# A change to a kernel

A Trainium2 kernel in raw Bass. Each change is traced through the code before it is run; then its result is given, and at the end why.

## The inputs

The reference program's inputs, by name, type and shape:

~~~text
x: float32 [8, 512, 1024]
ctx_512: float32 [8, 512, 256]
L0_ffn_select_weight: float32 [8, 1024, 8]
L0_ffn_select_mean_diff: float32 [8, 1024]
L0_ffn_imp_center: float32 [8]
L0_ffn_imp_slope: float32 [8]
L0_ffn_lora_update: float32 [8, 1024, 8]
L0_ffn_lora_degen: float32 [8, 1024, 8]
L0_ffn_bias_w: float32 [8, 1024]
L0_ffn_debias_w: float32 [8, 1024]
~~~

## The kernel

This version passes the check below. Parts that the changes do not touch are left out, as marked.

~~~python
import concourse.bass as bass
from concourse import mybir
from contextlib import ExitStack
def xattn_ffn(nc: bass.Bass, x, ctx_in, sel_w, sel_mu, imp_center, imp_slope, lora_up, lora_dn,
              bias_w, debias_w, out):
    f32, f16 = mybir.dt.float32, mybir.dt.float16
    ALU = mybir.AluOpType
    ACT = mybir.ActivationFunctionType
    AX = mybir.AxisListType
    P = 128
    B, S, E = x.shape
    CE = ctx_in.shape[2]
    D = 32
    KV = CE // D
    G = E // D // KV
    ST = S // P
    CB = CE // P
    NX, _, NS = sel_w.shape
    EC = E // P
    UNITS = B * KV
    TILES = B * ST
    EPS = 1e-5
    UP = 16.0
    EXP_SCALE = 1.0 / (UP * UP * D ** 0.5)
    SHIFT_UNIT = 4096.0
    NP3 = 3 * D
    STACK = NP3 + 1
    NE = NX * NS
    WC = 2 * NE + NX
    ONE_ROW = 96
    assert NE + NX <= ONE_ROW and G * D == P and S == 512 and NE + NX <= P
    q_scr = nc.dram_tensor("q_split", [B, 2, KV, P, S], f16, kind="Internal").ap()
    k_scr = nc.dram_tensor("k_split", [B, 2, CB, P, S], f16, kind="Internal").ap()
    o_scr = nc.dram_tensor("attended", [B, S, G, KV, D], f32, kind="Internal").ap()
    def wait(eng, sem, count):
        if not isinstance(count, int) or count > 0:
            eng.wait_ge(sem, count)
    with ExitStack() as keep:
        sem = lambda name: keep.enter_context(nc.semaphore(name))
        ident = keep.enter_context(nc.sbuf_tensor("ident", [P, P], f32))
        ones = keep.enter_context(nc.sbuf_tensor("ones", [P, P], f32))
        power = keep.enter_context(nc.sbuf_tensor("power", [P, 1], f32))
        consts_set, ident_set = sem("consts_set"), sem("ident_set")
        SLOTS = 4
        q_stack = keep.enter_context(nc.sbuf_tensor("q_stack", [STACK, SLOTS, G, S], f16))
        k_stack = keep.enter_context(nc.sbuf_tensor("k_stack", [STACK, SLOTS, S], f16))
        q_high = keep.enter_context(nc.sbuf_tensor("q_high", [P, SLOTS, S], f16))
        k_high = keep.enter_context(nc.sbuf_tensor("k_high", [P, SLOTS, S], f16))
        s_in = [sem(f"s_in{i}") for i in range(SLOTS)]
        m_in = [sem(f"m_in{i}") for i in range(SLOTS)]
        rows_set = sem("rows_set")
        def load_unit(sp, u):
            b, h, slot = u // KV, u % KV, u % SLOTS
            c, rows = h * D // P, slice(h * D % P, h * D % P + D)
            sp.dma_start(q_high[:, slot], q_scr[b, 0, h]).then_inc(m_in[slot], 16)
            for g in range(G):
                sp.dma_start(k_high[g * D:(g + 1) * D, slot], k_scr[b, 0, c, rows]).then_inc(m_in[slot], 16)
            for row, part in enumerate((0, 0, 1)):
                sp.dma_start(q_stack[row * D:(row + 1) * D, slot],
                             q_scr[b, part, h].rearrange("(g d) s -> d g s", d=D)).then_inc(s_in[slot], 16)
            for row, part in enumerate((0, 1, 0)):
                sp.dma_start(k_stack[row * D:(row + 1) * D, slot], k_scr[b, part, c, rows]).then_inc(s_in[slot], 16)
        xa0 = keep.enter_context(nc.sbuf_tensor("xa0", [P, ST, E], f32))
        at0 = keep.enter_context(nc.sbuf_tensor("at0", [P, ST, E], f32))
        GROUPS = 3
# ... lines 66 to 68 left out
        kb = lambda name, shape: keep.enter_context(nc.sbuf_tensor(name, shape, f32))
# ... lines 70 to 85 left out
        with ExitStack() as own:
            sb = lambda name, shape, dt: own.enter_context(nc.sbuf_tensor(name, shape, dt))
# ... lines 88 to 96 left out
            q_ps = own.enter_context(nc.psum_tensor("q_ps", [P, 2, KV, P], f32))
            k_ps = own.enter_context(nc.psum_tensor("k_ps", [P, 2, 4, P], f32))
# ... lines 99 to 102 left out
            turned, high_done, low_done = sem("turned"), sem("high_done"), sem("low_done")
            block = own.enter_context(nc.Block())
            def batches(eng, body):
                body(0, False)
                with eng.Fori(1, B - 1) as b:
                    body(b, False)
                body(B - 1, True)
            @block.sync
            def _(sp):
                def load(b, t):
                    n = ST * b + t
                    wait(sp, xn_done, n - ST + 1)
                    wait(sp, turned, n - ST + 1)
                    sp.dma_start(xin[:, t, :], x[bass.ds(b, 1), t * P:(t + 1) * P, :]
                                 .rearrange("o p e -> (o p) e")).then_inc(x_in[t], 16)
                    sp.dma_start(cin[:, t, :], ctx_in[bass.ds(b, 1), t * P:(t + 1) * P, :]
                                 .rearrange("o p e -> (o p) e")).then_inc(x_in[t], 16)
                def store(b, pair):
                    n = ST * b + 2 * pair
                    wait(sp, low_done, 2 * n + 4)
                    cols = slice(2 * pair * P, (2 * pair + 2) * P)
                    sp.dma_start(q_scr[bass.ds(b, 1), :, :, :, cols].rearrange("o l h p s -> p (o l h) s"),
                                 q_parts[:, pair].rearrange("p l h s -> p (l h) s")
                                 ).then_inc(split_out[pair], 16)
                    sp.dma_start(k_scr[bass.ds(b, 1), :, :, :, cols].rearrange("o l h p s -> p (o l h) s"),
                                 k_parts[:, pair].rearrange("p l h s -> p (l h) s")
                                 ).then_inc(split_out[pair], 16)
                def body(b, last):
                    for t in range(ST):
                        if not last:
                            load(b + 1, t)
                        elif t == 0:
                            for pair in range(2):
                                sp.wait_ge(split_out[pair], 32)
                            for u in range(SLOTS):
                                load_unit(sp, u)
                        if t % 2 == 1:
                            store(b, t // 2)
                for t in range(ST):
                    load(0, t)
                for dst, src in ((sel_sb, sel_w), (upd_sb, lora_up), (deg_sb, lora_dn)):
                    sp.dma_start(dst[:].rearrange("p n c s -> p n (c s)"),
                                 src.rearrange("n (p c) s -> p n (c s)", c=EC)).then_inc(w_in, 16)
                sp.dma_start(mu_sb[:], sel_mu.rearrange("n (p c) -> p n c", c=EC)).then_inc(w_in, 16)
                sp.dma_start(deb_sb[:], debias_w.rearrange("n (p c) -> p n c", c=EC)).then_inc(w_in, 16)
                sp.wait_ge(zeroed, 3)
                sp.dma_start(down[NE:NE + NX, :], bias_w).then_inc(w_in, 16)
                sp.dma_start(c_part[0:1, WC:WC + NX], imp_center.rearrange("(o n) -> o n", o=1)).then_inc(w_in, 16)
                sp.dma_start(c_part[0:1, WC + NX:], imp_slope.rearrange("(o n) -> o n", o=1)).then_inc(w_in, 16)
                batches(sp, body)
                for pair in range(2):
                    sp.wait_ge(split_out[pair], 32 * B)
                sp.wait_ge(w_in, 128)
            @block.gpsimd
            def _(pool):
                pool.memset(ident[:], 0.0).then_inc(ident_set, 1)
                pool.memset(ones[:], 1.0).then_inc(consts_set, 1)
                pool.memset(power[:], -0.5).then_inc(consts_set, 1)
                pool.wait_ge(ident_set, 1)
                pool.affine_select(out=ident[:], in_=ident[:], compare_op=ALU.not_equal, fill=1.0,
                                   base=0, pattern=[[-1, P]], channel_multiplier=1
                                   ).then_inc(consts_set, 1)
                pool.memset(c_part[:], 0.0).then_inc(zeroed, 1)
                pool.memset(down[:], 0.0).then_inc(zeroed, 1)
                pool.memset(mix[:], 0.0).then_inc(zeroed, 1)
                for n in range(NX):
                    pool.memset(rank[:, n:n + 1], float(NX - n)).then_inc(zeroed, 1)
                pool.wait_ge(zeroed, 3 + NX)
                pool.memset(down[ONE_ROW:ONE_ROW + 1, :], 1.0).then_inc(zeroed, 1)
                pool.wait_ge(zeroed, 4 + NX)
                pool.memset(k_stack[NP3:STACK], SHIFT_UNIT).then_inc(rows_set, 1)
                pool.wait_ge(rows_set, 1)
                pool.wait_ge(consts_set, 3)
                def body(b, last):
                    for t in range(ST):
                        n, k = ST * b + t, t % 2
                        wait(pool, var_ready, n + 1)
                        wait(pool, xn_done, n - 1)
                        pool.tensor_tensor(rstd[:, k:k + 1], var_eps[:, k:k + 1], power[:], ALU.pow
                                           ).then_inc(rstd_done, 1)
                batches(pool, body)
            @block.vector
            def _(dve):
                def low(out, ps, high, n, which):
                    wait(dve, high_done, 2 * n + 1 + which)
                    dve.scalar_tensor_tensor(out=out, in0=ps, scalar=UP, in1=high, op0=ALU.mult,
                                             op1=ALU.subtract).then_inc(low_done, 1)
                def low_q(n, t):
                    k, pair, cols = t % 2, t // 2 % 2, slice(t % 2 * P, (t % 2 + 1) * P)
                    low(q_parts[:, pair, 1, :, cols], q_ps[:, k], q_parts[:, pair, 0, :, cols], n, 0)
                def low_k(n, t):
                    k, pair, cols = t % 2, t // 2 % 2, slice(t % 2 * P, (t % 2 + 1) * P)
                    low(k_parts[:, pair, 1, :, cols], k_ps[:, k, 0:CB], k_parts[:, pair, 0, :, cols], n, 1)
                def variance(n, t, between):
                    k = t % 2
                    dve.wait_ge(x_in[t % ST], 32 * ((n - t % ST) // ST + 1))
                    dve.bn_stats(stats[:, k, 0, :], xin[:, t % ST, 0:512])
                    dve.bn_stats(stats[:, k, 1, :], xin[:, t % ST, 512:1024]).then_inc(stats_done, 1)
                    dve.wait_ge(stats_done, n + 1)
                    between()
                    dve.bn_aggr(mv[:, k, :], stats[:, k]).then_inc(mv_done, 1)
                def centre(n, t):
                    k = t % 2
                    dve.wait_ge(rstd_done, n + 1)
                    wait(dve, turned, n - 1)
                    dve.tensor_scalar(xn[:, k, :], xin[:, t % ST, :], mv[:, k, 0:1], rstd[:, k:k + 1],
                                      ALU.subtract, ALU.mult).then_inc(xn_done, 1)
                def eps(n, t):
                    k = t % 2
                    dve.wait_ge(mv_done, n + 1)
                    wait(dve, rstd_done, n - 1)
                    dve.tensor_scalar_add(var_eps[:, k:k + 1], mv[:, k, 1:2], EPS).then_inc(var_ready, 1)
                nothing = lambda: None
                def body(b, last):
                    for t in range(ST):
                        n = ST * b + t
                        before = not isinstance(n, int) or n > 0
                        more = not (last and t == ST - 1)
                        if more:
                            variance(n + 1, t + 1, lambda: centre(n, t))
                        else:
                            centre(n, t)
                        if before:
                            low_q(n - 1, t + 3)
                        if more:
                            eps(n + 1, t + 1)
                        if before:
                            low_k(n - 1, t + 3)
                variance(0, 0, nothing)
                eps(0, 0)
                batches(dve, body)
                low_q(TILES - 1, ST - 1)
                low_k(TILES - 1, ST - 1)
            @block.tensor
            def _(pe):
                pe.wait_ge(consts_set, 3)
                def body(b, last):
                    for t in range(ST):
                        n, k = ST * b + t, t % 2
                        pe.wait_ge(xn_done, n + 1)
                        wait(pe, low_done, 2 * n - 2)
                        for h in range(KV):
                            pe.transpose(q_ps[:, k, h, :], xn[:, k, h * P:(h + 1) * P], ident[:])
                        for c in range(CB):
                            ins = pe.transpose(k_ps[:, k, c, :], cin[:, t, c * P:(c + 1) * P], ident[:])
                        ins.then_inc(turned, 1)
                batches(pe, body)
            @block.scalar
            def _(act):
                def body(b, last):
                    for t in range(ST):
                        n, k, pair, half = ST * b + t, t % 2, t // 2, t % 2
                        cols = slice(half * P, (half + 1) * P)
                        act.wait_ge(turned, n + 1)
                        if half == 0:
                            wait(act, split_out[pair], 32 * b)
                        act.activation(q_parts[:, pair, 0, :, cols], q_ps[:, k], ACT.Copy, scale=UP
                                       ).then_inc(high_done, 1)
                        act.activation(k_parts[:, pair, 0, :, cols], k_ps[:, k, 0:CB], ACT.Copy, scale=UP
                                       ).then_inc(high_done, 1)
                batches(act, body)
        with ExitStack() as own:
            sb = lambda name, shape, dt: own.enter_context(nc.sbuf_tensor(name, shape, dt))
            row_max = sb("row_max", [P, 2, G * ST], f32)
            shift = sb("shift", [G * ST, 2, P], f16)
            v_in = sb("v_in", [P, 2, ST, D], f32)
            probs = sb("probs", [P, 2, ST, G, S], f32)
            sums = sb("sums", [P, 2, 2, G, S], f32)
            den_t = sb("den_t", [P, S], f32)
            inv = sb("inv", [P, 2, S // D], f32)
            o_t = sb("o_t", [P, 2, S], f32)
            HALF = KV // 2
            o_all = sb("o_all", [P, 2, S // D, HALF, D], f32)
            s_ps = own.enter_context(nc.psum_tensor("s_ps", [P, G, S], f32))
            st_ps = own.enter_context(nc.psum_tensor("st_ps", [P, 2, S], f32))
            o_ps = own.enter_context(nc.psum_tensor("o_ps", [P, S], f32))
            den_ps = own.enter_context(nc.psum_tensor("den_ps", [P, S], f32))
            shift_in = [sem("shift_in0"), sem("shift_in1")]
            v_sem = [sem("v_in0"), sem("v_in1")]
            a_out = [sem("a_out0"), sem("a_out1")]
            max_scored, reduced, max_turned = sem("max_scored"), sem("reduced"), sem("max_turned")
            shift_made, scored, exped, pv_done = sem("shift_made"), sem("scored"), sem("exped"), sem("pv_done")
            front_done, back_done, den_done = sem("front_done"), sem("back_done"), sem("den_done")
            o_taken, den_taken, inv_made, o_made = sem("o_taken"), sem("den_taken"), sem("inv_made"), sem("o_made")
            block = own.enter_context(nc.Block())
            NSC = ST * G
            AHEAD = 2
            live = lambda u: 0 <= u < UNITS
            @block.gpsimd
            def _(pool):
                def normalise(u):
                    half, h = u // HALF % 2, u % HALF
                    wait(pool, inv_made, u + 1)
                    wait(pool, o_taken, u + 1)
                    wait(pool, a_out[half], 64 * (u // KV))
                    pool.tensor_tensor(o_all[:, half, :, h, :],
                                       o_t[:, u % 2].rearrange("p (a d) -> p a d", d=D),
                                       inv[:, u % 2].unsqueeze(2).to_broadcast([P, S // D, D]),
                                       ALU.mult).then_inc(o_made, 1)
                for u in range(UNITS + 2):
                    if live(u - 1):
                        wait(pool, exped, NSC * u)
                        wait(pool, den_done, u - 2)
                        pool.tensor_tensor(sums[:, (u - 1) % 2, 1], probs[:, (u - 1) % 2, 2],
                                           probs[:, (u - 1) % 2, 3], ALU.add).then_inc(back_done, 1)
                    if live(u - 2):
                        normalise(u - 2)
                    if live(u):
                        wait(pool, exped, NSC * u + NSC // 2)
                        wait(pool, den_done, u - 1)
                        pool.tensor_tensor(sums[:, u % 2, 0], probs[:, u % 2, 0], probs[:, u % 2, 1],
                                           ALU.add).then_inc(front_done, 1)
            @block.sync
            def _(sp):
                def send_shift(u):
                    wait(sp, shift_made, u + 1)
                    sp.dma_start(q_stack[NP3:STACK, u % SLOTS].rearrange("r g s -> r (g s)"),
                                 shift[:, u % 2, :]).then_inc(shift_in[u % 2], 16)
                def load_v(u):
                    wait(sp, pv_done, ST * (u - 1))
                    sp.dma_start(v_in[:, u % 2], ctx_in[u // KV, :, u % KV * D:(u % KV + 1) * D]
                                 .rearrange("(t p) d -> p t d", p=P)).then_inc(v_sem[u % 2], 16)
                def store_half(u):
                    b, half = u // KV, u // HALF % 2
                    wait(sp, o_made, u + 1)
                    for g in range(G):
                        sp.dma_start(o_scr[b, :, g, half * HALF:(half + 1) * HALF, :]
                                     .rearrange("(a c) h d -> c a (h d)", c=D),
                                     o_all[g * D:(g + 1) * D, half].rearrange("c a h d -> c a (h d)")
                                     ).then_inc(a_out[half], 16)
                for u in range(-AHEAD, UNITS + 3):
                    if live(u + 1):
                        load_v(u + 1)
                        send_shift(u + 1)
                    if live(u - 3) and (u - 3) % HALF == HALF - 1:
                        store_half(u - 3)
                    if SLOTS <= u + 3 < UNITS:
                        wait(sp, scored, NSC * u)
                        load_unit(sp, u + 3)
                    if u == UNITS - 1:
                        for half in range(2):
                            sp.wait_ge(a_out[half], 64)
                        for t in range(ST):
                            sp.dma_start(xa0[:, t, :], x_tiles[t]).then_inc(t_in[t], 16)
                            sp.dma_start(at0[:, t, :], a_tiles[t]).then_inc(t_in[t], 16)
                for half in range(2):
                    sp.wait_ge(a_out[half], 64 * B)
            @block.tensor
            def _(pe):
                pe.wait_ge(rows_set, 1)
                def score_rows(u, t):
                    if t == 0:
                        wait(pe, m_in[u % SLOTS], 16 * (G + 1) * (u // SLOTS + 1))
                    wait(pe, reduced, ST * u + t)
                    for g in range(G):
                        rows = slice(g * D, (g + 1) * D)
                        last = pe.matmul(s_ps[:, g, :], q_high[rows, u % SLOTS, t * P:(t + 1) * P],
                                         k_high[rows, u % SLOTS, :], start=True, stop=True)
                    last.then_inc(max_scored, 1)
                def score_keys(u, t, pair):
                    if t == 0 and pair == 0:
                        wait(pe, s_in[u % SLOTS], 96 * (u // SLOTS + 1))
                        wait(pe, shift_in[u % 2], 16 * (u // 2 + 1))
                    for g in (2 * pair, 2 * pair + 1):
                        n = t * G + g
                        wait(pe, exped, NSC * u + n - 1)
                        pe.matmul(st_ps[:, n % 2, :], k_stack[:, u % SLOTS, t * P:(t + 1) * P],
                                  q_stack[:, u % SLOTS, g, :], start=True, stop=True).then_inc(scored, 1)
                def gather(u, t):
                    if t == 0:
                        wait(pe, v_sem[u % 2], 16 * (u // 2 + 1))
                        wait(pe, o_taken, u)
                    wait(pe, exped, NSC * u + G * (t + 1))
                    for g in range(G):
                        last = pe.matmul(o_ps[g * D:(g + 1) * D, :], v_in[:, u % 2, t, :],
                                         probs[:, u % 2, t, g, :], start=(t == 0), stop=(t == ST - 1))
                    last.then_inc(pv_done, 1)
                def denominators(u):
                    wait(pe, front_done, u + 1)
                    wait(pe, back_done, u + 1)
                    wait(pe, shift_made, min(u + 3, UNITS))
                    wait(pe, den_taken, u)
                    for part in range(2):
                        for g in range(G):
                            last = pe.matmul(den_ps[g * D:(g + 1) * D, :], ones[:, 0:D],
                                             sums[:, u % 2, part, g, :], start=(part == 0), stop=(part == 1))
                    last.then_inc(den_done, 1)
                def turn_max(u):
                    wait(pe, reduced, ST * (u + 1))
                    wait(pe, den_taken, u - 2)
                    wait(pe, shift_made, u)
                    pe.transpose(den_ps[0:G * ST, 0:P], row_max[:, u % 2, :], ident[:]).then_inc(max_turned, 1)
                def ffn_weights():
                    pe.wait_ge(reduced, ST * UNITS)
                    pe.wait_ge(prep, 1)
                    for half in range(2):
                        for i in range(4):
                            last = pe.transpose(s_ps[0:NE, half, i * P:(i + 1) * P],
                                                deg_cols[:, 4 * half + i, :], ident[:])
                        last.then_inc(down_turned, 1)
                    pe.wait_ge(prep, 5)
                    pe.matmul(s_ps[:, 2, 0:WC + 2 * NX], ones[:], c_part[:], start=True, stop=True
                              ).then_inc(folded, 1)
                for u in range(-AHEAD, UNITS + 2):
                    for t in range(ST):
                        if live(u + AHEAD):
                            score_rows(u + AHEAD, t)
                        if live(u):
                            score_keys(u, t, 0)
                        if t == 0:
                            if live(u - 1):
                                gather(u - 1, ST - 1)
                        elif live(u):
                            gather(u, t - 1)
                        if t == ST - 1 and live(u - 1):
                            denominators(u - 1)
                        if live(u):
                            score_keys(u, t, 1)
                        if t == 0 and live(u + 1):
                            turn_max(u + 1)
                    if u == UNITS - 1:
                        ffn_weights()
            @block.scalar
            def _(act):
                def ffn_weights():
                    for half in range(2):
                        act.wait_ge(down_turned, half + 1)
                        act.activation(down[0:NE, :].rearrange("m (p c) -> m c p", c=EC)[:, 4 * half:4 * half + 4, :],
                                       s_ps[0:NE, half].rearrange("m (c p) -> m c p", p=P), ACT.Copy
                                       ).then_inc(down_copied, 1)
                    act.wait_ge(folded, 1)
                    act.activation(cst[:], s_ps[:, 2, 0:WC + 2 * NX], ACT.Copy).then_inc(cst_done, 1)
                    act.wait_ge(cst_done, 1)
                    act.activation(neg_slope[:], cst[:, WC + NX:], ACT.Copy, scale=-1.0).then_inc(cst_done, 1)
                def make_shift(u):
                    wait(act, max_turned, u + 1)
                    wait(act, shift_in[u % 2], 16 * (u // 2))
                    act.activation(shift[:, u % 2, :], den_ps[0:G * ST, 0:P], ACT.Copy,
                                   scale=-1.0 / SHIFT_UNIT).then_inc(shift_made, 1)
                for u in range(-1, UNITS):
                    for t in range(ST):
                        if live(u):
                            s = u % 2
                            wait(act, pv_done, ST * (u - 2) + t + 1)
                            wait(act, front_done if t < ST // 2 else back_done, u - 1)
                            for g in range(G):
                                n = t * G + g
                                wait(act, scored, NSC * u + n + 1)
                                act.activation(probs[:, s, t, g, :], st_ps[:, n % 2, :], ACT.Exp,
                                               scale=EXP_SCALE).then_inc(exped, 1)
                        if t == 0 and live(u + 1):
                            make_shift(u + 1)
                ffn_weights()
            @block.vector
            def _(dve):
                def ffn_weights():
                    dve.wait_ge(w_in, 128)
                    dve.wait_ge(zeroed, 4 + NX)
                    for n, w in enumerate((sel_sb, upd_sb)):
                        dve.tensor_copy(w_all[:, :, n * NE:(n + 1) * NE].rearrange("p c (n s) -> p c n s", n=NX),
                                        w[:].rearrange("p n c s -> p c n s"))
                    dve.tensor_copy(deg_cols[:].rearrange("p c (n s) -> p c n s", n=NX),
                                    deg_sb[:].rearrange("p n c s -> p c n s"))
                    dve.tensor_scalar(w_all[:, :, 2 * NE:], mu_sb[:].rearrange("p n c -> p c n"), -2.0, None,
                                      ALU.mult).then_inc(prep, 1)
                    for n, (w, m) in enumerate(((sel_sb, mu_sb), (upd_sb, deb_sb))):
                        dve.tensor_tensor(prod[:, n], w[:].rearrange("p n c s -> p n s c"),
                                          m[:].unsqueeze(2).to_broadcast([P, NX, NS, EC]), ALU.mult)
                    dve.scalar_tensor_tensor(out=prod[:, 2, :, 0, :], in0=mu_sb[:], scalar=-1.0, in1=mu_sb[:],
                                             op0=ALU.mult, op1=ALU.mult).then_inc(prep, 1)
                    dve.wait_ge(prep, 2)
                    for n in range(2):
                        dve.reduce_sum(c_part[:, n * NE:(n + 1) * NE],
                                       prod[:, n].rearrange("p n s c -> p (n s) c"), AX.X).then_inc(prep, 1)
                    dve.reduce_sum(c_part[:, 2 * NE:WC], prod[:, 2, :, 0, :], AX.X).then_inc(prep, 1)
                def largest(u, t):
                    if t == 0:
                        wait(dve, max_turned, u - 1)
                    wait(dve, max_scored, ST * u + t + 1)
                    dve.reduce_max(row_max[:, u % 2, t:G * ST:ST], s_ps[:], AX.X).then_inc(reduced, 1)
                def take_rows(u):
                    wait(dve, pv_done, ST * (u + 1))
                    wait(dve, o_made, u - 1)
                    dve.transpose(o_t[:, u % 2, :], o_ps[:]).then_inc(o_taken, 1)
                def take_denominators(u):
                    wait(dve, den_done, u + 1)
                    wait(dve, inv_made, u)
                    dve.transpose(den_t[:], den_ps[:]).then_inc(den_taken, 1)
                def invert(u):
                    wait(dve, den_taken, u + 1)
                    wait(dve, o_made, u - 1)
                    dve.reciprocal(inv[:, u % 2, :], den_t[:, 0:S:D]).then_inc(inv_made, 1)
                for u in range(-AHEAD, UNITS + 2):
                    if u == UNITS - AHEAD:
                        ffn_weights()
                    for t in range(ST):
                        if live(u + AHEAD):
                            largest(u + AHEAD, t)
                        if t == 0 and live(u - 1):
                            take_rows(u - 1)
                        if t == 1 and live(u - 2):
                            invert(u - 2)
                        if t == ST - 1 and live(u - 1):
                            take_denominators(u - 1)
        with ExitStack() as own:
            sb = lambda name, shape, dt: own.enter_context(nc.sbuf_tensor(name, shape, dt))
            xa = [xa0] + [sb(f"xa{i}", [P, ST, E], f32) for i in range(1, GROUPS)]
            at = [at0, sb("at1", [P, ST, E], f32)]
            y = sb("y", [P, 2, E], f32)
            yT = sb("yT", [P, 2, EC, P], f32)
            x_out = sb("x_out", [P, ST, E], f32)
            mixT = sb("mixT", [P, ST, P], f32)
            stats = sb("stats3", [P, 2, 2, 6], f32)
            mv = sb("mv3", [P, GROUPS, ST, 2], f32)
            var_eps = sb("var_eps3", [P, 2], f32)
            neg_mean = sb("neg_mean", [P, 2], f32)
            rstd = sb("rstd3", [P, GROUPS, ST], f32)
            neg_mr = sb("neg_mr", [P, GROUPS, ST], f32)
            z_sb = sb("z_sb", [P, ST, WC], f32)
            sq = sb("sq", [P, ST, NE], f32)
            rows = sb("rows", [P, 12, ST, NX], f32)
            y_sq = sb("y_sq", [P, 2, ST], f32)
            top = sb("top", [P, 2, ST], f32)
            z_e = sb("z_e", [P, ST, NX], f32)
            x_scale = sb("x_scale", [P, GROUPS, ST], f32)
            skip_part = sb("skip_part", [P, ST], f32)
            y_ps = own.enter_context(nc.psum_tensor("y_ps", [P, 2, EC, P], f32))
            z_ps = own.enter_context(nc.psum_tensor("z_ps", [P, 2, 256], f32))
            mix_ps = own.enter_context(nc.psum_tensor("mix_ps", [P, ST, P], f32))
            r_ps = own.enter_context(nc.psum_tensor("r_ps", [P, E], f32))
            x_summed = sem("x_summed")
            t_out = [sem(f"t_out{i}") for i in range(ST)]
            ln_chain, gate_chain = sem("ln_chain"), sem("gate_chain")
            var_ready, rstd_done, y_done = sem("var_ready3"), sem("rstd_done3"), sem("y_done")
            y_turned, yT_done, z_done = sem("y_turned"), sem("yT_done"), sem("z_done")
            z_read, e_ready, e_done, mix_done = sem("z_read"), sem("e_ready"), sem("e_done"), sem("mix_done")
            mix_turned, mixT_done, r_done, final = sem("mix_turned"), sem("mixT_done"), sem("r_done"), sem("final")
            block = own.enter_context(nc.Block())
            def steps(eng, body):
                for q in range(B + 1):
                    body(q, q % GROUPS, q < B, q > 0)
            o_tiles = out.rearrange("b (t p) e -> (b t) p e", p=P)
            @block.sync
            def _(sp):
                def load(q, k, t):
                    n = ST * q + t
                    wait(sp, x_summed, n - 2 * ST + 1)
                    sp.dma_start(xa[k][:, t, :], x_tiles[n]).then_inc(t_in[ST * k + t], 16)
                    sp.dma_start(at[q % 2][:, t, :], a_tiles[n]).then_inc(t_in[ST * k + t], 16)
                def store(q, t):
                    n = ST * q + t
                    sp.wait_ge(final, n + 1)
                    sp.dma_start(o_tiles[n],
                                 x_out[:, t, :]).then_inc(t_out[t], 16)
                def body(q, k, more, before):
                    following = more and not (isinstance(q, int) and q == B - 1)
                    if following:
                        for t in range(ST - 1):
                            load(q + 1, (k + 1) % GROUPS, t)
                    if before and not (isinstance(q, int) and q == 1):
                        store(q - 2, ST - 1)
                    if following:
                        load(q + 1, (k + 1) % GROUPS, ST - 1)
                    if before:
                        for t in range(ST - 1):
                            store(q - 1, t)
                steps(sp, body)
                store(B - 1, ST - 1)
                for t in range(ST):
                    sp.wait_ge(t_out[t], 16 * B)
            @block.gpsimd
            def _(pool):
                def add(q, k, t):
                    wait(pool, t_in[ST * k + t], 32 * (q // GROUPS + 1))
                    pool.tensor_tensor(xa[k][:, t, :].rearrange("p (h g d) -> p h g d", h=KV, g=G),
                                       xa[k][:, t, :].rearrange("p (h g d) -> p h g d", h=KV, g=G),
                                       at[q % 2][:, t, :].rearrange("p (g h d) -> p h g d", h=KV, g=G),
                                       ALU.add).then_inc(x_summed, 1)
                for t in range(ST):
                    add(0, 0, t)
                def body(q, k, more, before):
                    for t in range(ST):
                        if more:
                            n = ST * q + t
                            wait(pool, var_ready, n + 1)
                            pool.tensor_tensor(rstd[:, k, t:t + 1], var_eps[:, t % 2:t % 2 + 1], power[:],
                                               ALU.pow).then_inc(rstd_done, 1)
                            wait(pool, rstd_done, 2 * n + 1)
                            pool.tensor_tensor(neg_mr[:, k, t:t + 1], rstd[:, k, t:t + 1],
                                               neg_mean[:, t % 2:t % 2 + 1], ALU.mult).then_inc(rstd_done, 1)
                    if q + 1 < B:
                        for t in range(ST):
                            add(q + 1, (k + 1) % GROUPS, t)
                steps(pool, body)
            @block.tensor
            def _(pe):
                def turn(q, t):
                    n = ST * q + t
                    wait(pe, y_done, n + 1)
                    wait(pe, yT_done, n - 1)
                    for c in range(EC):
                        last = pe.transpose(y_ps[:, t % 2, c, :], y[:, t % 2, c:E:EC], ident[:])
                    last.then_inc(y_turned, 1)
                def project(q, t):
                    n = ST * q + t
                    wait(pe, yT_done, n + 1)
                    if t % 2 == 0:
                        wait(pe, z_read, ST // 2 * q + t // 2)
                    for c in range(EC):
                        last = pe.matmul(z_ps[:, t % 2, 0:WC], yT[:, t % 2, c, :], w_all[:, c, :],
                                         start=(c == 0), stop=(c == EC - 1))
                    last.then_inc(z_done, 1)
                def turn_mix(q):
                    wait(pe, mix_done, q + 1)
                    wait(pe, mixT_done, q)
                    for t in range(ST):
                        last = pe.transpose(mix_ps[:, t, :], mix[:, t, :], ident[:])
                    last.then_inc(mix_turned, 1)
                def result(q, t):
                    n = ST * q + t
                    wait(pe, mixT_done, q + 1)
                    wait(pe, final, n)
                    for half in range(2):
                        last = pe.matmul(r_ps[:, half * 512:(half + 1) * 512], mixT[:, t, :],
                                         down[:, half * 512:(half + 1) * 512], start=True, stop=True)
                    last.then_inc(r_done, 1)
                def body(q, k, more, before):
                    following = more and not (isinstance(q, int) and q == B - 1)
                    if not before:
                        turn(q, 0)
                        turn(q, 1)
                        project(q, 0)
                        turn(q, 2)
                        project(q, 1)
                    if before:
                        turn_mix(q - 1)
                        result(q - 1, 0)
                    if more:
                        turn(q, 3)
                        project(q, 2)
                    if before:
                        result(q - 1, 1)
                    if following:
                        turn(q + 1, 0)
                    if more:
                        project(q, 3)
                    if before:
                        result(q - 1, 2)
                    if following:
                        turn(q + 1, 1)
                        project(q + 1, 0)
                    if before:
                        result(q - 1, 3)
                    if following:
# ... lines 657 to 660 left out
            def _(act):
                def normalise(q, k, t):
                    n = ST * q + t
                    wait(act, rstd_done, 2 * n + 2)
                    wait(act, y_turned, n - 1)
                    act.activation(y[:, t % 2, :], xa[k][:, t, :], ACT.Identity, scale=rstd[:, k, t:t + 1],
                                   bias=neg_mr[:, k, t:t + 1]).then_inc(y_done, 1)
                def copy_yT(q, t):
                    n = ST * q + t
                    wait(act, y_turned, n + 1)
                    wait(act, z_done, n - 1)
                    act.activation(yT[:, t % 2], y_ps[:, t % 2], ACT.Copy).then_inc(yT_done, 1)
                def body(q, k, more, before):
                    following = more and not (isinstance(q, int) and q == B - 1)
                    after = (k + 1) % GROUPS
                    if not before:
                        normalise(q, k, 0)
                        normalise(q, k, 1)
                        copy_yT(q, 0)
                        normalise(q, k, 2)
                        copy_yT(q, 1)
                        normalise(q, k, 3)
                        copy_yT(q, 2)
                    if before:
                        wait(act, mix_turned, q)
                        act.activation(mixT[:], mix_ps[:], ACT.Copy).then_inc(mixT_done, 1)
                    if following:
                        normalise(q + 1, after, 0)
                    if more:
                        copy_yT(q, 3)
                    if following:
                        normalise(q + 1, after, 1)
                        copy_yT(q + 1, 0)
                        normalise(q + 1, after, 2)
                    if more:
                        wait(act, e_ready, q + 1)
                        act.activation(z_e[:], rows[:, 7], ACT.Exp).then_inc(e_done, 1)
                    if following:
                        copy_yT(q + 1, 1)
                        normalise(q + 1, after, 3)
                        copy_yT(q + 1, 2)
                steps(act, body)
            @block.vector
            def _(dve):
                LN = 2
                ARGS, GATE = 7, 15
                def moments(q, k, t):
                    n, s = ST * q + t, t % 2
                    wait(dve, x_summed, n + 1)
                    dve.bn_stats(stats[:, s, 0, :], xa[k][:, t, 0:512])
                    dve.bn_stats(stats[:, s, 1, :], xa[k][:, t, 512:1024]).then_inc(ln_chain, 1)
                    dve.wait_ge(ln_chain, LN * n + 1)
                    dve.bn_aggr(mv[:, k, t, :], stats[:, s]).then_inc(ln_chain, 1)
                    dve.wait_ge(ln_chain, LN * n + 2)
                    wait(dve, rstd_done, 2 * n - 2)
                    dve.tensor_scalar(neg_mean[:, s:s + 1], mv[:, k, t, 0:1], -1.0, None, ALU.mult)
                    dve.tensor_scalar_add(var_eps[:, s:s + 1], mv[:, k, t, 1:2], EPS).then_inc(var_ready, 1)
                def read_z(q, pair):
                    n = ST * q + 2 * pair
                    wait(dve, mix_done, q)
                    wait(dve, z_done, n + 2)
                    dve.tensor_tensor(z_sb[:, 2 * pair:2 * pair + 2, :], z_ps[:, :, 0:WC],
                                      cst[:, 0:WC].unsqueeze(1).to_broadcast([P, 2, WC]), ALU.subtract
                                      ).then_inc(z_read, 1)
                row = lambda j: rows[:, j]
                over = lambda v: v.unsqueeze(1).to_broadcast([P, ST, NX])
                each = lambda v: v.unsqueeze(2).to_broadcast([P, ST, NX])
                def linker(q, done):
                    count = [done]
                    def link(ins):
                        count[0] += 1
                        ins.then_inc(gate_chain, 1)
                        dve.wait_ge(gate_chain, GATE * q + count[0])
                    return link, count
                def scores(q, k):
# ... lines 736 to 749 left out
                    dve.tensor_scalar_min(row(7), row(6), 87.0).then_inc(e_ready, 1)
                    assert count[0] == ARGS, count
                def gates(q, k):
                    link, count = linker(q, ARGS)
# ... lines 754 to 767 left out
                    dve.tensor_tensor(mix[:, :, 0:NE].rearrange("p t (n s) -> p t n s", n=NX),
                                      z_sb[:, :, NE:2 * NE].rearrange("p t (n s) -> p t n s", n=NX),
                                      mix[:, :, NE:NE + NX].unsqueeze(3).to_broadcast([P, ST, NX, NS]),
                                      ALU.mult).then_inc(mix_done, 1)
                    assert count[0] == GATE, count
                def finish(q, k, t):
                    n = ST * q + t
                    wait(dve, r_done, n + 1)
                    wait(dve, t_out[t], 16 * q)
                    dve.scalar_tensor_tensor(out=x_out[:, t, :], in0=xa[k][:, t, :],
                                             scalar=x_scale[:, k, t:t + 1], in1=r_ps[:], op0=ALU.mult,
                                             op1=ALU.add).then_inc(final, 1)
                def body(q, k, more, before):
                    following = more and not (isinstance(q, int) and q == B - 1)
                    after, last = (k + 1) % GROUPS, (k - 1) % GROUPS
                    if not before:
                        for t in range(ST):
                            moments(q, k, t)
# ... lines 786 to 789 left out
                    if following:
                        moments(q + 1, after, 1)
                    if before:
                        finish(q - 1, last, 0)
                    if following:
                        moments(q + 1, after, 2)
                    if before:
                        finish(q - 1, last, 1)
                    if following:
                        moments(q + 1, after, 3)
                    if more:
                        read_z(q, 1)
                        scores(q, k)
                    if before:
                        finish(q - 1, last, 2)
                    if more:
                        gates(q, k)
                    if before:
                        finish(q - 1, last, 3)
                steps(dve, body)
_INS = ['x', 'ctx_512', 'L0_ffn_select_weight', 'L0_ffn_select_mean_diff', 'L0_ffn_imp_center',
        'L0_ffn_imp_slope', 'L0_ffn_lora_update', 'L0_ffn_lora_degen', 'L0_ffn_bias_w',
        'L0_ffn_debias_w']
def kernel(**inputs):
# ... lines 814 to 819 left out
    for name in _INS:
        a = _np.ascontiguousarray(inputs[name])
        arrays[f"in_{name}_dram"] = a
        args.append(nc.dram_tensor(f"in_{name}_dram", a.shape, _mybir.dt.from_np(a.dtype), kind="ExternalInput").ap())
    args.append(nc.dram_tensor("out_0_dram", inputs['x'].shape, _mybir.dt.float32, kind="ExternalOutput").ap())
# ... lines 825 to 828 left out
~~~

## The check

Each version is built for the chip and then run in the instruction-level simulator with its race detector on. The run must end, and the outputs must be finite and agree with the reference within bounds. A version can fail by a data race, a semaphore race, a deadlock, NaN or inf, wrong values, a read of memory that it has not written, or a refusal by the build. The simulator fills memory that was never written with NaN and refuses most reads of bytes that still belong to an earlier tile. The race detector takes semaphore waits and drains, with what follows from them, as order. Queue order serves between TensorE's matmuls and transposes, except in the row-tile case below; on another engine it does not order a compute instruction's write after an earlier compute instruction's read, whatever the distance. It also counts as data races, when nothing orders them, two engines on one PSUM bank and 32-partition quadrant, reads included; two matmuls from different row tiles of one tiling mode into one bank and quadrant; and two Pool instructions in which different Q7 cores both read or both write the same 16 partitions, the cores being counted from each operand's start partition. A wait on an engine's compute instruction covers its earlier compute instructions. Most reads of SBUF or PSUM bytes last written under another tensor's name are refused, padding included.

## Change 1, to the kernel above

~~~diff
--- before.py
+++ after.py
@@ -263,6 +263,7 @@
                 batches(act, body)
         with ExitStack() as own:
             sb = lambda name, shape, dt: own.enter_context(nc.sbuf_tensor(name, shape, dt))
+            BANKS = 3
             row_max = sb("row_max", [P, 2, G * ST], f32)
             shift = sb("shift", [G * ST, 2, P], f16)
             v_in = sb("v_in", [P, 2, ST, D], f32)
@@ -274,9 +275,8 @@
             HALF = KV // 2
             o_all = sb("o_all", [P, 2, S // D, HALF, D], f32)
             s_ps = own.enter_context(nc.psum_tensor("s_ps", [P, G, S], f32))
-            st_ps = own.enter_context(nc.psum_tensor("st_ps", [P, 2, S], f32))
+            st_ps = own.enter_context(nc.psum_tensor("st_ps", [P, BANKS, S], f32))
             o_ps = own.enter_context(nc.psum_tensor("o_ps", [P, S], f32))
-            den_ps = own.enter_context(nc.psum_tensor("den_ps", [P, S], f32))
             shift_in = [sem("shift_in0"), sem("shift_in1")]
             v_sem = [sem("v_in0"), sem("v_in1")]
             a_out = [sem("a_out0"), sem("a_out1")]
@@ -288,6 +288,11 @@
             NSC = ST * G
             AHEAD = 2
             live = lambda u: 0 <= u < UNITS
+            PLACES, MAX_PLACE, DEN_PLACE = NSC + 2, G, NSC - 1
+            place = lambda n: n + (n >= MAX_PLACE) + (n + 1 >= DEN_PLACE)
+            score_at = {place(n): n for n in range(NSC)}
+            assert PLACES % BANKS == 0 and MAX_PLACE not in score_at and DEN_PLACE not in score_at
+            bank_of = lambda at: at % BANKS
             @block.gpsimd
             def _(pool):
                 def normalise(u):
@@ -359,14 +364,22 @@
                         last = pe.matmul(s_ps[:, g, :], q_high[rows, u % SLOTS, t * P:(t + 1) * P],
                                          k_high[rows, u % SLOTS, :], start=True, stop=True)
                     last.then_inc(max_scored, 1)
+                def bank_free(u, at):
+                    step, before = (u, at - BANKS) if at >= BANKS else (u - 1, at - BANKS + PLACES)
+                    if before == MAX_PLACE:
+                        wait(pe, shift_made, min(step + 2, UNITS))
+                    elif before == DEN_PLACE:
+                        wait(pe, den_taken, min(step, UNITS))
+                    else:
+                        wait(pe, exped, min(NSC * step + score_at[before] + 1, NSC * UNITS))
                 def score_keys(u, t, pair):
                     if t == 0 and pair == 0:
                         wait(pe, s_in[u % SLOTS], 96 * (u // SLOTS + 1))
                         wait(pe, shift_in[u % 2], 16 * (u // 2 + 1))
                     for g in (2 * pair, 2 * pair + 1):
                         n = t * G + g
-                        wait(pe, exped, NSC * u + n - 1)
-                        pe.matmul(st_ps[:, n % 2, :], k_stack[:, u % SLOTS, t * P:(t + 1) * P],
+                        bank_free(u, place(n))
+                        pe.matmul(st_ps[:, bank_of(place(n)), :], k_stack[:, u % SLOTS, t * P:(t + 1) * P],
                                   q_stack[:, u % SLOTS, g, :], start=True, stop=True).then_inc(scored, 1)
                 def gather(u, t):
                     if t == 0:
@@ -380,18 +393,16 @@
                 def denominators(u):
                     wait(pe, front_done, u + 1)
                     wait(pe, back_done, u + 1)
-                    wait(pe, shift_made, min(u + 3, UNITS))
-                    wait(pe, den_taken, u)
+                    bank_free(u + 1, DEN_PLACE)
                     for part in range(2):
                         for g in range(G):
-                            last = pe.matmul(den_ps[g * D:(g + 1) * D, :], ones[:, 0:D],
+                            last = pe.matmul(st_ps[g * D:(g + 1) * D, bank_of(DEN_PLACE), :], ones[:, 0:D],
                                              sums[:, u % 2, part, g, :], start=(part == 0), stop=(part == 1))
                     last.then_inc(den_done, 1)
                 def turn_max(u):
                     wait(pe, reduced, ST * (u + 1))
-                    wait(pe, den_taken, u - 2)
-                    wait(pe, shift_made, u)
-                    pe.transpose(den_ps[0:G * ST, 0:P], row_max[:, u % 2, :], ident[:]).then_inc(max_turned, 1)
+                    bank_free(u - 1, MAX_PLACE)
+                    pe.transpose(st_ps[0:G * ST, bank_of(MAX_PLACE), 0:P], row_max[:, u % 2, :], ident[:]).then_inc(max_turned, 1)
                 def ffn_weights():
                     pe.wait_ge(reduced, ST * UNITS)
                     pe.wait_ge(prep, 1)
@@ -437,7 +448,7 @@
                 def make_shift(u):
                     wait(act, max_turned, u + 1)
                     wait(act, shift_in[u % 2], 16 * (u // 2))
-                    act.activation(shift[:, u % 2, :], den_ps[0:G * ST, 0:P], ACT.Copy,
+                    act.activation(shift[:, u % 2, :], st_ps[0:G * ST, bank_of(MAX_PLACE), 0:P], ACT.Copy,
                                    scale=-1.0 / SHIFT_UNIT).then_inc(shift_made, 1)
                 for u in range(-1, UNITS):
                     for t in range(ST):
@@ -448,7 +459,7 @@
                             for g in range(G):
                                 n = t * G + g
                                 wait(act, scored, NSC * u + n + 1)
-                                act.activation(probs[:, s, t, g, :], st_ps[:, n % 2, :], ACT.Exp,
+                                act.activation(probs[:, s, t, g, :], st_ps[:, bank_of(place(n)), :], ACT.Exp,
                                                scale=EXP_SCALE).then_inc(exped, 1)
                         if t == 0 and live(u + 1):
                             make_shift(u + 1)
@@ -487,7 +498,7 @@
                 def take_denominators(u):
                     wait(dve, den_done, u + 1)
                     wait(dve, inv_made, u)
-                    dve.transpose(den_t[:], den_ps[:]).then_inc(den_taken, 1)
+                    dve.transpose(den_t[:], st_ps[:, bank_of(DEN_PLACE), :]).then_inc(den_taken, 1)
                 def invert(u):
                     wait(dve, den_taken, u + 1)
                     wait(dve, o_made, u - 1)
~~~

### Trace

1. The hunks in order, without judgement.
   - `BANKS = 3` is added.
   - `st_ps` grows from 2 to 3 banks and `den_ps` is removed.
   - `PLACES, MAX_PLACE, DEN_PLACE`, `place`, `score_at` and `bank_of` are new, with an assert.
   - `bank_free` is new on TensorE. In `score_keys` it replaces the wait on `exped`, and the index `n % 2` becomes `bank_of(place(n))`.
   - `denominators` writes `st_ps`, losing the waits `shift_made >= min(u + 3, UNITS)` and `den_taken >= u`.
   - `turn_max` writes `st_ps`, losing `den_taken >= u - 2` and `shift_made >= u`.
   - `make_shift`, the Exp activations and `take_denominators` read the new banks.

2. Constants and space. G = 4, S = 512 and ST = 4, so NSC = 16, PLACES = 18, MAX_PLACE = 4 and DEN_PLACE = 15. `place` maps n 0..3 to 0..3, n 4..13 to 5..14, and n 14, 15 to 16, 17. Places 4 and 15 stay free and 18 % 3 = 0, so the assert holds. PSUM use is `s_ps` 4 banks, `st_ps` 3 and `o_ps` 1. That is 8, exactly the bank count.

3. Does TensorE issue in place order? Step u, t=0 issues n=0,1, then `gather(u-1,3)`, then n=2,3, then `turn_max(u+1)` (place 4). t=1 and t=2 issue n=4..11. t=3 issues n=12,13 (places 13,14), `gather(u,2)`, `denominators(u-1)` (place 15), then n=14,15 (places 16,17). The order matches. `turn_max(u+1)` calls `bank_free(u, 4)` and `denominators(u-1)` calls `bank_free(u, 15)`, so the step arguments agree too.

4. Middle trip, step u. Bank 0 holds places 0,3,6,9,12,15; bank 1 holds 1,4,7,10,13,16; bank 2 holds the rest.
   - Place 0 waits on DEN_PLACE of step u-1: `den_taken >= u-1`. Step u-1 ran `denominators(u-2)`, whose read is increment u-1. Exact.
   - Place 4 waits `exped >= 16u+2`, covering n=1.
   - Place 7 waits `shift_made >= u+2`, the count given by `make_shift(u+1)`. Exact.
   - Place 15 waits `exped >= 16u+12`, covering n=11 of place 12.
   The steady state is ordered.

5. First trips. In step -1 only `turn_max(0)` writes, in bank 1; its wait value is negative and skipped, and nothing earlier uses that tensor. In step 0, place 1 (bank 1) looks at place 16 of step -1, a skipped wait. Could n=1 overwrite the turned maxima before `make_shift(0)` reads them? `score_keys(0,0,0)` first does `wait(pe, shift_in[u % 2], 16 * (u // 2 + 1))`. That DMA is issued after `wait(sp, shift_made, u + 1)`, so the read comes first. In step 1, place 0 gets `den_taken >= 0`, skipped, because step 0 has no denominators. The last bank 0 user is n=11 of step 0, and place 17 of step 0 waited `exped >= 14`, which covers it.

6. Last score step, u = UNITS-1. `turn_max(UNITS)` is not live, so place 4 is empty. Place 7 waits `shift_made >= UNITS`, already met, and says nothing about n=1 in bank 1. Place 5 (n=4), earlier in the queue, waits `exped >= 16u+3`, which includes n=1. That gap is closed.

7. Step UNITS. No scores are live, so the `den_taken` wait of place 0 never happens there. `gather(UNITS-1, 3)` runs, then `denominators(UNITS-1)` writes `st_ps[..., 0, :]`. Its waits are `front_done >= UNITS`, `back_done >= UNITS`, and `bank_free(UNITS, 15)`. The latter has before = 12, so it takes the score branch: `exped >= min(16*UNITS+12, 16*UNITS)`. The previous writer of bank 0 is `denominators(UNITS-2)` in step UNITS-1, since places 16 and 17 use banks 1 and 2. Its reader is VectorE: `dve.transpose(den_t[:], st_ps[:, bank_of(DEN_PLACE), :])`, raising `den_taken` to UNITS-1. The removed line `wait(pe, den_taken, u)` required exactly UNITS-1 here. Does anything else order that read before the new matmuls?

8. Transitive routes, followed one by one. The read stands in VectorE's trip UNITS-1 at t=3.
   - `back_done = UNITS`: Pool does `back(UNITS-1)` in trip UNITS before `normalise(UNITS-2)`. The latest earlier `normalise` is of UNITS-3, waiting `inv_made >= UNITS-2` and `o_taken >= UNITS-2`. `invert(UNITS-3)` is VectorE trip UNITS-1, t=1, ahead of the read. Pool's other waits are on `exped`, `a_out` and `den_done`; `den_done` is TensorE's own increment and says nothing of the read.
   - `front_done = UNITS` is earlier still.
   - `exped = 16*UNITS`: ScalarE waits on `scored`, `pv_done`, `front_done`, `back_done` at u-1, `max_turned` and `shift_in`. None comes after this read.
   - `gather(UNITS-1, 0)` waits `o_taken >= UNITS-1`, which is `take_rows(UNITS-2)`, VectorE trip UNITS-1, t=0. That is before t=3.
   - TensorE's `ffn_weights` waits `reduced >= ST*UNITS` (last in VectorE trip UNITS-3) and `prep >= 5` (VectorE's start of trip UNITS-2). Both are too early.
   No path remains.

9. Severity. The two accesses are a TensorE write and a VectorE read of the same bytes in bank 0, all quadrants. The Trainium skill's PSUM page says the hardware does not arbitrate such access and that it must be guarded by semaphore per bank and quadrant. In time, Pool's last add and the tail of scores probably let the transpose finish first, so values may come out right. The detector goes by waits, however, and none connects the pair.

10. Remaining places. Deadlock: place 0 of step u needs `take_denominators(u-2)`. VectorE reaches that after `largest(u+1, 3)`, whose `score_rows` TensorE issued earlier in step u-1, and after `invert(u-3)`, which needs older work. There is no cycle. Place 7 needs `make_shift(u+1)`, placed on ScalarE after the n=0..3 Exps, and TensorE issued those scores and `turn_max` already. That closes too. Operands: the transpose output `st_ps[0:16, 1, 0:128]` is fp32 within one bank, and each matmul writes one bank with `start=True`. These are legal. Every read covers bytes just written under the name `st_ps`. The omitted lines in `body`, `gates`, `kernel` and `scores` do not bear on this section.

11. Weighing. Build, space, indices and waiting order hold, and so do the steady state and the start. One fault stands: at the tail, `denominators(UNITS-1)` may overwrite bank 0 while `take_denominators(UNITS-2)` still reads it, because the `den_taken` wait moved to a score place that does not exist in step UNITS. The forecast is a reported data race on that bank, with neither hang nor wrong values before it.

Verdict before the run: it fails with a data race (chance of passing: 5 in 100).

### Result

The version failed with a data race.

~~~text
PsumBankConflict: PSUM bank conflict (core 0): PE WRITE(st_ps) and the earlier DVE READ(st_ps) both use PSUM bank 4, partitions 0-31, and nothing orders them: the earlier instruction is DVE instruction #678 and engine PE is only synchronized with DVE instructions through #677.
Prior Instruction I-12236 : DVE StreamTranspose wait:S[inv_made]>=62 out=[dt.float32@den_t_set:[[512, 128], [1, 512]]] in=[dt.float32@st_ps_set:[[1536, 128], [1, 512]]]  update:S[den_taken]++1
Current Instruction I-8337 :  PE Matmult wait:S[exped]>=1024 out=[dt.float32@st_ps_set:[[1536, 32], [1, 512]]] in=[dt.float32@sums_set+4096:[[8192, 128], [1, 512]], dt.float32@ones_set:[[128, 128], [1, 32]]] start_tensor_calc=True stop_tensor_calc=False tile_size=(128, 32) tile_position=(0, 0) 
~~~

## Trying a fix

Step 7 found this. `exped>=1024` is 16*UNITS, so UNITS is 64 and the PE Matmult is `denominators(63)`. The DVE transpose waiting `inv_made>=62` is `take_denominators(62)`. Bank 4 is `st_ps` bank 0. The repair restores `den_taken >= u` in `denominators`.

~~~diff
--- before.py
+++ after.py
@@ -395,4 +395,5 @@
                     wait(pe, back_done, u + 1)
                     bank_free(u + 1, DEN_PLACE)
+                    wait(pe, den_taken, u)
                     for part in range(2):
                         for g in range(G):
~~~

The last `denominators` now waits for `den_taken >= 63`, the increment of the reported transpose. In earlier steps place 0 already waited for the same count, so no new ordering arises there. VectorE reaches that transpose in trip 63 on older work, so no cycle forms. Three banks stay shared and PSUM still takes eight. A second fault hidden behind this late one remains possible, though bank order at the start, middle and end was recounted without finding one. Chance of passing: 93 in 100.

The patched version passed the check.

The pass confirms that the missing wait was the reported fault and that no second one lay behind it in this check; the patched version was not run on a chip. The patch cures the race. It adds order only in step UNITS, since place 0 already asks for the same count in every earlier step that issues scores. The three shared banks are kept, and the printed code shows no other place to mend.

## Why change 1 failed

A write into a shared bank must be ordered after another engine's last real read of the same bank and 32-partition quadrant, by its own wait or through others. `bank_free` names the place three earlier, which serves only while that place is issued. In step UNITS no scores are issued, so the capped `exped` count says nothing of VectorE's read. Before the change `wait(pe, den_taken, u)` protected it. A chip would be exposed too: by the Trainium skill's PSUM page, an overlap raises an error and can corrupt the read.

The trace in hindsight. The forecast was right. Steps 7 and 8 decided it, and both hold: step 7 found that no place 0 exists in step UNITS and that `bank_free` falls to `exped`, and step 8 closed every other route. The pass with the single wait restored agrees with them.

The step 9 remark that the transpose probably finishes first is a guess about timing, which neither run settles. One detail of step 10 is false: not every matmul has `start=True`. The second pass of `denominators` has `start=(part == 0)`, which is False there, and adds to the first pass's sums. That is legal, since nothing else writes that bank between the two passes, so the forecast is unaffected. No deciding step rested on left-out lines.

To carry over. When a rotation of shared PSUM banks replaces explicit waits, run the guard for the last step, where some places are never issued: a wait derived from an absent place, especially one capped by `min`, may say nothing about the bank's real last reader.
